# A change to a kernel

A Trainium2 kernel in Tile for eight cores. Each change is traced through the code before it is run; then its result is given, and at the end why.

## The inputs

From the reference program:

~~~python
kernel_name = 'mk_vit_tower_cls_d1_tok_img1024_r4_2f946e'
~~~

The reference program's inputs, by name, type and shape, before any split over the cores:

~~~text
x: bfloat16 [64, 3, 96, 96]
cls_tok: bfloat16 [1, 1, 256]
L0_tok_W: bfloat16 [768, 256]
L0_tok_b: bfloat16 [256]
L0_attn_norm1_w: bfloat16 [256]
L0_attn_norm1_b: bfloat16 [256]
L0_attn_wq: bfloat16 [256, 256]
L0_attn_bq: bfloat16 [256]
L0_attn_wk: bfloat16 [256, 256]
L0_attn_bk: bfloat16 [256]
L0_attn_wv: bfloat16 [256, 256]
L0_attn_bv: bfloat16 [256]
L0_attn_wg: bfloat16 [256, 256]
L0_attn_bg: bfloat16 [256]
L0_attn_wo: bfloat16 [256, 256]
L0_attn_bo: bfloat16 [256]
L0_attn_gn_w: bfloat16 [256]
L0_attn_gn_b: bfloat16 [256]
L0_attn_norm2_w: bfloat16 [256]
L0_attn_norm2_b: bfloat16 [256]
L0_attn_w_in: bfloat16 [256, 1364]
L0_attn_b_in: bfloat16 [1364]
L0_attn_w_out: bfloat16 [682, 256]
L0_attn_b_out: bfloat16 [256]
L0_ffn_gate_w: bfloat16 [64, 256]
L0_ffn_gate_bias: bfloat16 [64]
L0_ffn_eg_w: bfloat16 [64, 128, 256]
L0_ffn_eu_w: bfloat16 [64, 128, 256]
L0_ffn_ed_w: bfloat16 [64, 256, 128]
L0_ffn_sg_w: bfloat16 [256, 256]
L0_ffn_su_w: bfloat16 [256, 256]
L0_ffn_sd_w: bfloat16 [256, 256]
~~~

## The kernel

This version passes the check below. Parts that the changes do not touch are left out, as marked.

~~~python
import numpy as np
from concourse import bass, mybir
BF, F16, F32 = mybir.dt.bfloat16, mybir.dt.float16, mybir.dt.float32
ACT = mybir.ActivationFunctionType
ALU = mybir.AluOpType
AX = mybir.AxisListType
EPS = 1e-5
TILES = [(0, 111), (112, 111), (224, 74)]
FCH = [(j * 128, min(128, 682 - j * 128)) for j in range(6)]
T = 298
def input_shard_spec():
    ax = ("core_a", "core_b", "hbm")
    return {"x": (ax, None, None, None), "L0_ffn_eg_w": (ax, None, None), "L0_ffn_eu_w": (ax, None, None),
            "L0_ffn_ed_w": (ax, None, None)}
def _consts():
    import ml_dtypes
    ident = np.eye(128, dtype=np.float32)
    gamma = 1.0 - 2.0 ** (-5.0 - np.arange(16))
    tok = np.arange(111)
    img, pos = tok // 37, tok % 37
    diff = pos[None, :] - pos[:, None]
    ok = (img[None, :] == img[:, None]) & (diff >= 0)
    D = np.zeros((128, 4, 2, 2, 111), np.float32)
    for r in range(4):
        for ch in range(2):
            for par in range(2):
                h = ch * 8 + r * 2 + par
                D[:111, r, ch, par, :] = np.where(ok, 0.25 * gamma[h] ** np.maximum(diff, 0), 0.0)
    ind = np.zeros((2, 111), np.float32)
    ind[0, pos == 0] = 1.0
    ind[1, pos != 0] = 1.0
    par = np.zeros((128, 2), np.float32)
    p = np.arange(128)
    par[(p // 16) % 2 == 0, 0] = 1.0
    par[(p // 16) % 2 == 1, 1] = 1.0
    bf = ml_dtypes.bfloat16
    e64 = np.arange(64, dtype=np.float32)
    slot = e64 % 8 // 2 * 16 + e64 // 8 * 2 + e64 % 2
    lists = np.zeros((128, 130), np.float32)
    lists[:64] = np.concatenate([(slot[:, None] > slot[None, :]).astype(np.float32), np.ones((64, 64), np.float32), slot[:, None],
                                 slot[:, None]], 1)
    fl = np.zeros((128, 68), np.float32)
    fl[:64, 0:64] = e64[None, :]
    fl[:64, 64] = e64
    fl[:, 65:67] = par
    indp = np.zeros((128, 176), np.float32)
    indp[0, 112:] = slot + 1.0
    indp[:2, :111] = ind
    raw = lambda a, dt: np.ascontiguousarray(a.astype(dt)).view(np.uint16)
    blob = np.concatenate([raw(ident, bf), raw(ident, np.float16), raw(lists, bf), raw(indp, bf), raw(fl, np.float32)], 1)
    return dict(blob=blob.view(bf), D=D.reshape(128, -1).astype(np.float16))
def kernel(tc, ins, outs):
    nc = tc.nc
    out = outs[0]
    C = {k: nc.inline_tensor(v, name="cst_" + k) for k, v in _consts().items()}
    w = {k.replace("L0_attn_", "").replace("L0_ffn_", "").replace("L0_", ""): v for k, v in ins.items()}
    from contextlib import ExitStack
    ENG = mybir.EngineType
    I32 = mybir.dt.int32
    with ExitStack() as es:
        cp = es.enter_context(tc.tile_pool(name="const", bufs=1))
        sp = es.enter_context(tc.tile_pool(name="work", bufs=1))
        dp = es.enter_context(tc.tile_pool(name="dram", bufs=1, space=bass.MemoryType.DRAM))
        def load(eng, shape, src, name, dt=BF):
            t = cp.tile(shape, dt, name=name)
            eng.dma_start(out=t[:], in_=src)
            return t
        epst = cp.tile([128, 2], F32, name="epst")
        nc.vector.memset(epst[:, 0:1], EPS)
        nc.vector.memset(epst[:, 1:2], EPS * EPS)
        zero = cp.tile([128, 256], BF, name="zero")
        nc.vector.memset(zero[:], 0.0)
        xs = cp.tile([96, 3, 8, 96], BF, name="xs", tag="xs")
        xv = w["x"].rearrange("b c (g py) w -> c b g (py w)", py=8)
        blob = cp.tile([128, 698], BF, name="blob")
        tokw = cp.tile([128, 6, 256], BF, name="tokw")
        tv = w["tok_W"].rearrange("(k p) e -> p k e", p=128)
        for c in range(3):
            nc.sync.dma_start(out=xs[:, c].rearrange("p py w -> p (py w)"), in_=xv[c])
            if c == 0:
                nc.sync.dma_start(out=blob[:, 0:698], in_=C["blob"][:, :])
        nc.sync.dma_start(out=tokw[:], in_=tv)
        identb, identh = blob[:, 0:128], blob[:, 128:256].bitcast(F16)
        lists, ind = blob[0:64, 256:386], blob[0:2, 386:498]
        slotrow, iot, par = blob[0:1, 498:562], blob[0:64, 562:692].bitcast(F32), blob[:, 692:696].bitcast(F32)
        clsb = cp.tile([2, 256], BF, name="clsb")
        nc.sync.dma_start(out=clsb[0:1, :], in_=w["cls_tok"].rearrange("a b e -> (a b) e"))
        nc.sync.dma_start(out=clsb[1:2, :], in_=w["tok_b"][None, :])
        vecs = [cp.tile([32, 128], BF, name=f"vecs{a}") for a in range(2)]
        for t in vecs:
            nc.gpsimd.memset(t[:], 0.0)
        VI = {}
# ... lines 93 to 102 left out
        for k, off in (("bu", 0), ("bgg", 682)):
            nc.gpsimd.dma_start(out=vecs[1][row:row + 5, :], in_=w["b_in"][off:off + 640].rearrange("(a p) -> a p", p=128))
            nc.gpsimd.dma_start(out=vecs[1][row + 5:row + 6, 0:42], in_=w["b_in"][off + 640:off + 682][None, :])
            VI[k] = 32 + row
            row += 6
        rows = cp.tile([1, 3, 256], BF, name="rows")
        W = {}
        wen = cp.tile([128, 8, 3, 256], BF, name="wen", tag="big")
        def load_experts(a, b):
            nc.sync.dma_start(out=wen[:, a:b, 0, :], in_=w["eg_w"][a:b].rearrange("l i h -> i l h"))
            nc.sync.dma_start(out=wen[:, a:b, 1, :], in_=w["eu_w"][a:b].rearrange("l i h -> i l h"))
            nc.sync.dma_start(out=wen[:, a:b, 2, :], in_=w["ed_w"][a:b].rearrange("l (p k) i -> p l (k i)", k=2))
        W["wv"] = load(nc.sync, [128, 2, 256], w["wv"].rearrange("(k p) e -> p k e", p=128), "wv")
        load_experts(0, 2)
        for k in ["wq", "wk", "wg"]:
            W[k] = load(nc.sync, [128, 2, 256], w[k].rearrange("(k p) e -> p k e", p=128), k)
        nc.sync.dma_start(out=rows[:, 0, :], in_=w["bv"][None, :])
        load_experts(2, 4)
        Dm = load(nc.sync, [128, 4, 444], C["D"][:, :].rearrange("p (r f) -> p r f", r=4), "Dm", F16)
        load_experts(4, 8)
        W["wo"] = load(nc.sync, [128, 2, 256], w["wo"].rearrange("(k p) e -> p k e", p=128), "wo")
        nc.sync.dma_start(out=rows[:, 1, :], in_=w["bo"][None, :])
        w_in = load(nc.sync, [128, 2, 1364], w["w_in"].rearrange("(k p) e -> p k e", p=128), "w_in")
        w_out = cp.tile([128, 6, 256], BF, name="w_out")
        nc.sync.dma_start(out=w_out[:, 0:5, :], in_=w["w_out"][0:640, :].rearrange("(k p) e -> p k e", p=128))
        nc.sync.dma_start(out=w_out[0:42, 5, :], in_=w["w_out"][640:682, :])
        nc.sync.dma_start(out=rows[:, 2, :], in_=w["b_out"][None, :])
        gw = load(nc.sync, [64, 256], w["gate_w"][:, :], "gw")
        gbias = cp.tile([128, 64], BF, name="gbias")
        nc.sync.dma_start(out=gbias[:], in_=w["gate_bias"][None, :].broadcast_to([128, 64]))
        wsn = cp.tile([128, 2, 3, 256], BF, name="wsn")
        nc.sync.dma_start(out=wsn[:, :, 0, :], in_=w["sg_w"].rearrange("(c p) h -> p c h", p=128))
        nc.sync.dma_start(out=wsn[:, :, 1, :], in_=w["su_w"].rearrange("(c p) h -> p c h", p=128))
        for c in range(2):
            nc.sync.dma_start(out=wsn[:, c, 2, :].rearrange("p (k i) -> p k i", k=2),
                              in_=w["sd_w"][:, c * 128:c * 128 + 128].rearrange("(p k) i -> p k i", k=2))
        pinned = cp.tile([1, 1], F32, name="pinned")
        onesr = cp.tile([1, 128], BF, name="onesr")
        nc.gpsimd.memset(onesr[:], 1.0)
        def pin(func, dep):
            nc.scalar.activation(pinned[:], dep, func, bias=epst[0:1, 0:1], scale=0.0)
        pin(ACT.Sqrt, epst[0:1, 0:1])
        V = lambda k, j=0: vec[VI[k] // 32][:, VI[k] % 32 + j:VI[k] % 32 + j + 1]
        with tc.tile_pool(name="psA", bufs=2, space=bass.MemoryType.PSUM) as ps, \
                tc.tile_pool(name="psS", bufs=1, space=bass.MemoryType.PSUM) as psS, \
                tc.tile_pool(name="wk", bufs=2) as wk:
            def padded(name, width=T):
                t = sp.tile([128, 2, width], F16, name=name)
                nc.gpsimd.memset(t[:, :, 111:112], 0.0)
                nc.gpsimd.memset(t[:, :, 223:224], 0.0)
                return t
            pT = sp.tile([128, 6, 8, 37], BF, name="pT")
            nc.vector.memset(pT[:, :, :, 0:1], 0.0)
            xnT, x2T, xT = padded("xnT"), padded("x2T"), padded("xT")
            sTp = [cp.tile([128, 4, 462], F16, name="sT0"), sp.tile([128, 4, 462], F16, name="sT1")]
            for t in sTp:
                nc.gpsimd.memset(t[:, :, 444:462], 0.0)
            comb = sp.tile([128, 3, 64], F16, name="comb")
            nc.gpsimd.memset(comb[:], 0.0)
            onec = cp.tile([128, 1], F16, name="onec")
            nc.gpsimd.memset(onec[:], 1.0)
            lst = sp.tile([1, 72], I32, name="lst")
            nc.gpsimd.memset(lst[:], 0)
            wsT = sp.tile([128, 2, 6, 128], BF, name="wsT")
            weT = sp.tile([128, 8, 6, 128], BF, name="weT")
            wall = dp.tile([4, 8, 2, 128, 768], BF, name="wall")
            mvs = [sp.tile([128, 3, 2], F32, name=f"mv{i}") for i in range(2)]
            for t in mvs:
                nc.vector.memset(t[:], 1.0)
            vec = [None, None]
            def rsqrt(dst, src, tmp):
                nc.vector.tensor_scalar(dst.bitcast(I32), src.bitcast(I32), -0.5, float(0x5F3759DF), op0=ALU.mult, op1=ALU.add)
                for _ in range(2):
                    nc.vector.scalar_tensor_tensor(tmp, dst, -0.5, dst, op0=ALU.mult, op1=ALU.mult)
                    nc.vector.tensor_tensor(tmp, tmp, src, op=ALU.mult)
                    nc.vector.scalar_tensor_tensor(dst, tmp, 1.5, dst, op0=ALU.add, op1=ALU.mult)
            def prep_out(wp, dst, e1):
                e1(dst[:, 0:4], wp[:, 0:4])
                e1(dst[:, 4:6].rearrange("p a f -> p (a f)").rearrange("p (h k) -> p k h", k=2), wp[:, 4:6])
            def prep_in(src, tag):
                wp = (psS if tag[0] == "S" else ps).tile([128, 6, 128], BF, tag=tag, name="wp")
                sv = src.rearrange("p a f -> p (a f)")
                for b in range(6):
                    nc.tensor.transpose(wp[:, b, :], sv[:, b * 128:b * 128 + 128], identb[:])
                return wp
            def prep(src, dst, tag, e1):
                prep_out(prep_in(src, tag), dst, e1)
            ac, vc = nc.scalar.copy, nc.vector.tensor_copy
            es2 = es.enter_context(ExitStack())
            cc = es2.enter_context(tc.collective(replica_groups=[list(range(8))], shared_outs=[wall[:]], sems=1))
            (recv,) = cc.sems
            def send(pc):
                cc.remote_dma_broadcast_einops(wall[pc], weT[:, 2 * pc:2 * pc + 2].rearrange("p l a f -> p l (a f)"),
                                               remote_sem=recv, repeat="R p l f -> S R l p f")
            def tr2(z, n):
                tp = [ps.tile([128, 112], F16, tag="AB"[ch], name="p" + "AB"[ch]) for ch in range(2)]
                for ch in range(2):
                    nc.tensor.transpose(tp[ch][:, :n], z[:n, ch * 128:(ch + 1) * 128], identh[0:n, 0:n])
                return tp
            def warm(k):
                for _ in range(k):
                    nc.tensor.matmul(dummy[:], zero[:, 0:128], zero[:], start=True, stop=True)
            def warm2(k):
                for j in range(k):
                    d = ps.tile([128, 256], F32, tag="AB"[j % 2], name="p" + "AB"[j % 2])
                    nc.tensor.matmul(d[:], zero[:, 0:128], zero[:], start=True, stop=True)
            def affine(tp, n, t0, dst, kw, kb):
                nc.scalar.activation(dst[:, 0, t0:t0 + n], tp[0][:, :n], ACT.Identity, bias=V(kb, 0), scale=V(kw, 0))
                nc.vector.tensor_scalar(dst[:, 1, t0:t0 + n], tp[1][:, :n], V(kw, 1), V(kb, 1), op0=ALU.mult, op1=ALU.add)
            def vec_prep(a):
                vps = ps.tile([128, 32], BF, tag="A", name="pA")
                nc.tensor.transpose(vps[:], vecs[a][:], identb[0:32, 0:32])
                vec[a] = cp.tile([128, 32], F32, name=f"vec{a}")
                vc(vec[a][:], vps[:])
            man = es2.enter_context(tc.manual_schedule(engines={ENG.PE, ENG.DVE, ENG.Activation, ENG.Pool}))
            dummy = psS.tile([128, 256], F32, tag="S3", name="dummy")
            warm(11)
            xr = sp.tile([96, 3, 6, 8, 16], BF, name="xr")
            hp = [psS.tile([128, 256], F32, tag=f"S{i}", name=f"hp{i}") for i in range(3)]
            pv = pT[:].rearrange("p k b t -> p k (b t)")
            h = [sp.tile([128, 256], F32, name=f"h{i}") for i in range(3)]
            x0 = [sp.tile([128, 256], F32, name=f"x0{i}") for i in range(3)]
            def patch_in(c):
                vc(xr[:, c], xs[:, c].rearrange("p py (gw px) -> p gw py px", px=16))
                pp = ps.tile([128, 6, 96], BF, tag="A", name="pA")
                for g in range(6):
                    nc.tensor.transpose(pp[:, g, :], xr[:, c, g].rearrange("p py px -> p (py px)"), identb[0:96, 0:96])
                return pp
            def patch_out(c, pp):
                for half in range(2):
                    dst = pT[:, c * 2 + half, :, 1:37].rearrange("p b (gh gw) -> p gw b gh", gw=6)
                    src = pp[:].rearrange("p gw (b gh ph) -> p ph gw b gh", b=8, gh=6)[:, half]
                    (vc if c == 1 else ac)(dst, src)
            def embed(i, kc):
                t0, n = TILES[i]
                nc.tensor.matmul(hp[i][:n], pv[:, kc, i * 111:i * 111 + n], tokw[:, kc, :], start=kc == 0, stop=False)
# ... lines 239 to 249 left out
            wvc = cp.tile([128, 2, 256], F16, name="wvc")
            mwv = cp.tile([128, 32], F32, name="mwv")
            bvc = cp.tile([1, 256], F16, name="bvc")
            mbv = cp.tile([1, 16], F32, name="mbv")
# ... lines 254 to 258 left out
            rsx = [sp.tile([128, 1], F32, name=f"rsx{i}") for i in range(3)]
            mv1, zs, rz = [], [], []
            for i, (t0, n) in enumerate(TILES):
# ... lines 262 to 264 left out
                st = wk.tile([128, 6], F32, tag="st")
                mv = sp.tile([128, 2], F32, name=f"mvx{i}")
                r2 = sp.tile([128, 1], F32, name=f"rsz{i}")
# ... lines 268 to 273 left out
            def ln1z(i):
                n = TILES[i][1]
                nc.vector.reciprocal(rz[i][:n], rz[i][:n])
                z = wk.tile([128, 256], F16, tag="z", name="z")
                nc.vector.tensor_scalar(z[:n], hp[i][:n], mv1[i][:n, 0:1], rz[i][:n], op0=ALU.subtract, op1=ALU.mult)
                return tr2(z, n)
            dummy = psS.tile([128, 256], F32, tag="S3", name="dummy1")
            vec_prep(0)
            bkm = cp.tile([128, 2], F32, name="bkm")
            bkm0 = cp.tile([128, 2], F32, name="bkm0")
# ... lines 284 to 303 left out
            def x0f(i):
                n = TILES[i][1]
                nc.gpsimd.tensor_scalar(x0[i][:n], h[i][:n], mv1[i][:n, 0:1], rsx[i][:n], op0=ALU.subtract, op1=ALU.mult)
            x0f(0)
            qT = sp.tile([128, 2, T], F16, name="qT")
            kT = [sp.tile([128, 2, T], F16, name=f"kT{j}") for j in range(2)]
            gate = sp.tile([128, 2, T], F16, name="gate")
            gatew = sp.tile([128, 2, T], F16, name="gatew")
            gateb = sp.tile([128, 2, T], F16, name="gateb")
            def pr(wm, ch, tag):
                p = ps.tile([128, T], F32, tag=tag, name="p" + tag)
                for k in range(2):
                    nc.tensor.matmul(p[:], W[wm][:, k, ch * 128:ch * 128 + 128], xnT[:, k, :], start=k == 0, stop=k == 1)
                return p
            def vproj(i, tag, e):
                t0, n = TILES[i]
                vp = ps.tile([128, 256], F32, tag=tag, name="p" + tag)
                for k in range(2):
                    nc.tensor.matmul(vp[:n], xnT[:, k, t0:t0 + n], wvc[:, k, :], start=k == 0, stop=False)
                nc.tensor.matmul(vp[:n], onesr[:, :n], bvc[:], start=False, stop=True)
                v = sp.tile([128, 256], F16, name=f"v{i}")
                e(v[:n], vp[:n])
                return v
# ... lines 327 to 359 left out
            gb32 = cp.tile([128, 64], F32, name="gb32")
# ... lines 361 to 365 left out
            def scores(i, rows):
                t0, n = TILES[i]
                for r in rows:
                    t = psS.tile([128, 4, 111], F32, tag=f"S{r}", name="sps")
                    for ch in range(2):
                        for j in range(2):
                            nc.tensor.matmul(t[:n, ch * 2 + j, :n], kT[j][r * 32:r * 32 + 32, ch, t0:t0 + n],
                                             qT[r * 32:r * 32 + 32, ch, t0:t0 + n], start=True, stop=True)
                    sps[i, r] = t
            q3 = lambda a, n: a.rearrange("p (a q) -> p a q", a=4)[:, :, :n]
            def raw(i, r):
                n = TILES[i][1]
                t = wk.tile([128, 444], F16, tag="raw", name="raw")
                ac(q3(t[:n], n), sps[i, r][:n, :, :n])
                raws[i, r] = t
            def mask(i, r):
                n = TILES[i][1]
                src = q3(raws[i, r][:n], n) if r % 2 else sps[i, r][:n, :, :n]
                nc.vector.tensor_tensor(q3(sTp[i % 2][:n, r, 0:444], n), src, q3(Dm[:n, r, :], n), op=ALU.mult)
            def av(i):
                n = TILES[i][1]
                rp = rps[i] = ps.tile([128, 256], F32, tag="B", name="pB")
                for hd in range(16):
                    ch, r, j = hd // 8, (hd % 8) // 2, hd % 2
                    c0 = (ch * 2 + j) * 111
                    nc.tensor.matmul(rp[:, hd * 16:hd * 16 + 16], sTp[i % 2][:n, r, c0:c0 + 128], vs[i][:n, hd * 16:hd * 16 + 16],
                                     start=True, stop=True)
                sq = sqs[i] = wk.tile([128, 256], F32, tag="sq", name="sq")
                nc.scalar.activation(sq[:n], rp[:n], ACT.Square, scale=0.25)
            def proj0(i):
                t0, n = TILES[i]
                ap_ = aps[i] = ps.tile([128, 256], F32, tag="A", name="pA")
                for ch in range(2):
                    nc.tensor.matmul(ap_[:n], gateb[:, ch, t0:t0 + n], W["wo"][:, ch, :], start=ch == 0, stop=False)
                nc.tensor.matmul(ap_[:n], onesr[:, :n], rows[:, 1, :], start=False, stop=False)
            def red(i):
                n = TILES[i][1]
                var = vars_[i] = wk.tile([128, 16], F32, tag="var", name="var")
                nc.vector.tensor_reduce(var[:n], sqs[i][:n].rearrange("p (h d) -> p h d", d=16), AX.X, ALU.add)
                nc.scalar.activation(var[:n], var[:n], ACT.Sqrt, bias=epst[:n, 0:1])
            def gnm(i):
                n = TILES[i][1]
                var = vars_[i]
                nc.vector.reciprocal(var[:n], var[:n])
                gn = gns[i] = wk.tile([128, 256], F16, tag="z", name="gn")
                nc.vector.tensor_tensor(gn[:n].rearrange("p (h d) -> p h d", d=16), rps[i][:n].rearrange("p (h d) -> p h d", d=16),
                                        var[:n].unsqueeze(2).broadcast_to([n, 16, 16]), op=ALU.mult)
                tps[i] = tr2(gn, n)
            def mTf(i):
                t0, n = TILES[i]
                mT = wk.tile([128, 2, 111], F16, tag="mT")
                for ch in range(2):
                    nc.vector.tensor_tensor(mT[:, ch, :n], tps[i][ch][:, :n], gatew[:, ch, t0:t0 + n], op=ALU.mult)
                ap_ = aps[i]
                for ch in range(2):
                    nc.tensor.matmul(ap_[:n], mT[:, ch, :n], W["wo"][:, ch, :], start=False, stop=ch == 1)
            def ln2a(i):
                n = TILES[i][1]
                x1 = x1s[i] = wk.tile([128, 256], F32, tag="x1", name="x1")
                nc.vector.tensor_tensor(x1[:n], aps[i][:n], x0[i][:n], op=ALU.add)
                rr[i] = sp.tile([128, 256], F32, name=f"r1{i}")
                nc.gpsimd.tensor_tensor(rr[i][:n], x1[:n], h[i][:n], op=ALU.add)
                hi[i] = sp.tile([128, 256], F16, name=f"hi{i}")
                lo[i] = sp.tile([128, 256], F16, name=f"lo{i}")
                nc.gpsimd.tensor_copy(hi[i][:n], rr[i][:n])
                nc.gpsimd.tensor_tensor(lo[i][:n], rr[i][:n], hi[i][:n], op=ALU.subtract)
                st = wk.tile([128, 6], F32, tag="st")
                mv = wk.tile([128, 2], F32, tag="mv")
                rs = wk.tile([128, 1], F32, tag="rs")
# ... lines 435 to 440 left out
            def ln2z(i, mv, rs):
                t0, n = TILES[i]
                rq = wk.tile([128, 1], F32, tag="rq", name="rq")
                nc.vector.reciprocal(rq[:n], rs[:n])
                z = wk.tile([128, 256], F16, tag="z2", name="z2")
                if i == 2:
                    nc.vector.tensor_scalar(z[:n], x1s[i][:n], mv[:n, 0:1], rq[:n], op0=ALU.subtract, op1=ALU.mult)
                else:
                    nm = wk.tile([128, 1], F32, tag="nm")
                    nc.vector.scalar_tensor_tensor(nm[:n], mv[:n, 0:1], -1.0, rq[:n], op0=ALU.mult, op1=ALU.mult)
                    nc.scalar.activation(z[:n], x1s[i][:n], ACT.Identity, bias=nm[:n], scale=rq[:n])
                return z
            def ln2t(i, z):
                tps[i] = tr2(z, TILES[i][1])
            def ln2c(i):
                t0, n = TILES[i]
                affine(tps[i], n, t0, x2T, "norm2_w", "norm2_b")
# ... lines 458 to 513 left out
            yp = [psS.tile([128, 256], F32, tag=f"S{i}", name=f"y{i}") for i in range(3)]
            def res(i):
                t0, n = TILES[i]
                nc.tensor.matmul(yp[i][:n], onesr[:, :n], rows[:, 2, :], start=True, stop=False, skip_group_check=True)
                for part in (hi, lo):
                    nc.tensor.matmul(yp[i][:n], identh[0:n, 0:n], part[i][:n], start=False, stop=False, skip_group_check=True)
# ... lines 520 to 530 left out
            gT = cp.tile([128, 2, 64], BF, name="gT")
            def ffn_down(j, f):
                fn = FCH[j][1]
                for i, (t0, n) in enumerate(TILES):
                    nc.tensor.matmul(yp[i][:n], f[:fn, t0:t0 + n], w_out[:fn, j, :], start=False, stop=j == 5, skip_group_check=True)
            fl = None
            for j, (f0, fn) in enumerate(FCH):
                up = ps.tile([128, T], F32, tag="A", name="pA")
                gp = ps.tile([128, T], F32, tag="B", name="pB")
                for k in range(2):
                    nc.tensor.matmul(up[:fn], w_in[:, k, f0:f0 + fn], x2T[:, k, :], start=k == 0, stop=k == 1)
                for k in range(2):
                    nc.tensor.matmul(gp[:fn], w_in[:, k, 682 + f0:682 + f0 + fn], x2T[:, k, :], start=k == 0, stop=k == 1)
                s = wk.tile([128, T], F16, tag="s")
                nc.scalar.activation(s[:fn], up[:fn], ACT.Silu, bias=V("bu", j)[:fn])
                f = wk.tile([128, T], F16, tag="f")
                nc.vector.scalar_tensor_tensor(f[:fn], gp[:fn], V("bgg", j)[:fn], s[:fn], op0=ALU.add, op1=ALU.mult)
                if j > 0:
                    ffn_down(j - 1, fl)
                if j == 1:
                    gps = psS.tile([128, 2, 64], BF, tag="S3", name="gps")
                    for ch in range(2):
                        nc.tensor.transpose(gps[:, ch, :], gw[:, ch * 128:(ch + 1) * 128], identb[0:64, 0:64])
                    vc(gT[:], gps[:])
                if j == 5:
                    pin(ACT.Sqrt, s[0:1, 0:1])
                fl = f
            ffn_down(5, fl)
            lp = psS.tile([128, 3, 64], F32, tag="S3", name="lp")
            nc.vector.memset(lp[:], 0.0)
            mv3 = [sp.tile([128, 2], F32, name=f"mvy{i}") for i in range(3)]
            rs3 = [sp.tile([128, 1], F32, name=f"rsy{i}") for i in range(3)]
            def ln3s(i):
                n = TILES[i][1]
                st = wk.tile([128, 6], F32, tag="st", name="st")
                nc.vector.bn_stats(st[:n], yp[i][:n])
                nc.vector.bn_aggr(mv3[i][:n], st[:n])
                nc.scalar.activation(rs3[i][:n], mv3[i][:n, 1:2], ACT.Sqrt, bias=epst[:n, 0:1])
            def ln3z(i):
                n = TILES[i][1]
                rq = wk.tile([128, 1], F32, tag="rq", name="rq")
                nc.vector.reciprocal(rq[:n], rs3[i][:n])
                z = wk.tile([128, 256], F16, tag="z", name="z")
                if i > 0:
                    nc.vector.tensor_scalar(z[:n], yp[i][:n], mv3[i][:n, 0:1], rq[:n], op0=ALU.subtract, op1=ALU.mult)
                else:
                    nm = wk.tile([128, 1], F32, tag="nm", name="nm")
                    nc.vector.scalar_tensor_tensor(nm[:n], mv3[i][:n, 0:1], -1.0, rq[:n], op0=ALU.mult, op1=ALU.mult)
                    nc.scalar.activation(z[:n], yp[i][:n], ACT.Identity, bias=nm[:n], scale=rq[:n])
                return z
            def ln3t(i, tp):
                t0, n = TILES[i]
                for ch in range(2):
                    vc(xT[:, ch, t0:t0 + n], tp[ch][:, :n])
                for ch in range(2):
                    nc.tensor.matmul(lp[:n, i, :], xT[:, ch, t0:t0 + n], gT[:, ch, :], start=ch == 0, stop=ch == 1)
            sc = sp.tile([128, 3, 64], F32, name="sc")
            gs = sp.tile([128, 3, 8], F32, name="gs")
            m8 = sp.tile([128, 3, 8], F32, name="m8")
            t8 = sp.tile([128, 3, 8], F32, name="t8")
            cw = sp.tile([128, 3, 64], F16, name="cw")
            e8 = lambda a: a.rearrange("p (g e) -> p g e", e=8)
            def route(i):
                nc.vector.scalar_tensor_tensor(sc[:, i], sc[:, i], 0.5, gb32[:], op0=ALU.mult, op1=ALU.add)
                nc.vector.tensor_reduce(gs[:, i], e8(sc[:, i]), AX.X, ALU.max)
            def route2(i):
                nc.vector.scalar_tensor_tensor(e8(sc[:, i]), gs[:, i].unsqueeze(2).broadcast_to([128, 8, 8]), m8[:, i, 3:4], e8(sc[:, i]),
                                               op0=ALU.is_ge, op1=ALU.mult)
            def tanh(i):
                nc.scalar.activation(sc[:, i], lp[:, i], ACT.Tanh, scale=0.5)
            def gu(wg):
                gp = ps.tile([128, T], F32, tag="A", name="pA")
                up = ps.tile([128, T], F32, tag="B", name="pB")
                for k in range(2):
                    nc.tensor.matmul(gp[:], wg(k), xT[:, k, 0:T], start=k == 0, stop=k == 1)
                for k in range(2):
                    nc.tensor.matmul(up[:], wg(2 + k), xT[:, k, 0:T], start=k == 0, stop=k == 1)
                s = wk.tile([128, T], F16, tag="s", name="s")
                nc.scalar.activation(s[:], gp[:], ACT.Silu)
                return s, up
            def down(m, wd, last=False):
                for i, (t0, n) in enumerate(TILES):
                    nc.tensor.matmul(yp[i][:n], m[:, t0:t0 + n], wd, start=False, stop=last, skip_group_check=True)
            def mx(i):
                nc.vector.max(m8[:, i], gs[:, i])
            def top(i):
                nc.vector.max(t8[:, i], sc[:, i])
            def sel(i):
                nc.vector.tensor_scalar(cw[:, i], sc[:, i], t8[:, i, 5:6], None, op0=ALU.is_ge)
# ... lines 620 to 636 left out
            for c in range(2):
                s, up = gu(lambda b, c=c: wsT[:, c, b, :])
                upc = wk.tile([128, T], F32, tag="upc", name="upc")
                ac(upc[:], up[:])
                m = wk.tile([128, T], F16, tag="ms", name="ms")
                nc.gpsimd.tensor_tensor(m[:], upc[:], s[:], op=ALU.mult)
                ms.append(m)
            def shared(c):
                down(ms[c], wsT[:, c, 4:6, :].rearrange("p a f -> p (a f)"))
# ... lines 646 to 658 left out
            sm = sp.tile([128, 3], F32, name="sm")
            nc.vector.tensor_reduce(sm[:, 0:2], t8[:, 0:2, 0:6], AX.X, ALU.add)
            sel(2)
            nc.vector.tensor_reduce(sm[:, 2:3], t8[:, 2, 0:6], AX.X, ALU.add)
            dummy = psS.tile([128, 256], F32, tag="S3", name="dummy4")
            warm(2)
            cnt = psS.tile([64, 68], F32, tag="S3", name="cnt")
            for i, (t0, n) in enumerate(TILES):
                nc.tensor.matmul(cnt[0:1, 0:64], onec[:n], cw[:n, i, :], start=i == 0, stop=i == 2)
            for i, (t0, n) in enumerate(TILES):
                nc.tensor.matmul(cnt[:, 64:65], cw[:n, i, :], onec[:n], start=i == 0, stop=i == 2)
            nc.vector.tensor_scalar(sm[:], sm[:], 1e-8, None, op0=ALU.add)
            rowv = sp.tile([1, 64], F32, name="rowv")
            top8 = sp.tile([1, 8], F32, name="top8")
            lstA = sp.tile([1, 8], I32, name="lstA")
            used = sp.tile([64, 1], BF, name="used")
            usedf = sp.tile([64, 1], F32, name="usedf")
            nc.vector.scalar_tensor_tensor(rowv[:], cnt[0:1, 0:64], 0.0, slotrow, op0=ALU.is_gt, op1=ALU.mult)
            nc.vector.tensor_scalar(used[:], cnt[:, 64:65], 0.0, None, op0=ALU.is_gt)
            nc.vector.max(top8[:], rowv[:])
            vc(usedf[:], used[:])
            nc.vector.tensor_scalar(lstA[:], top8[:], -1.0, 0.0, op0=ALU.add, op1=ALU.max)
            cq = psS.tile([64, 4], F32, tag="S3", name="cq")
            nc.tensor.matmul(cq[:, 0:1], lists[:, 0:64], used[:], start=True, stop=True)
            nc.tensor.matmul(cq[:, 1:2], lists[:, 64:128], used[:], start=True, stop=True)
            shared(0)
            warm2(2)
            nc.vector.reciprocal(sm[:], sm[:])
            t4 = sp.tile([64, 2], F32, name="t4")
            vc(t4[:], cq[:, 0:2])
            def combf(i):
                nc.vector.scalar_tensor_tensor(comb[:, i], cw[:, i], sm[:, i:i + 1], sc[:, i], op0=ALU.mult, op1=ALU.mult)
            oneh = sp.tile([64, 64], F16, name="oneh")
            combf(0)
            nc.vector.tensor_scalar(oneh[:], iot[:, 0:64], t4[:, 0:1], usedf[:], op0=ALU.is_equal, op1=ALU.mult)
            vc(lst[:, 0:1], t4[0:1, 1:2])
            combf(1)
            combf(2)
            lp_ = psS.tile([1, 64], F32, tag="S3", name="lp_")
            nc.tensor.matmul(lp_[:], lists[:, 128:129], oneh[:], start=True, stop=True)
            vc(lst[:, 4:68], lp_[:])
            shared(1)
            ctp = psS.tile([64, T], F16, tag="S3", name="ctp")
            for i, (t0, n) in enumerate(TILES):
                m = min(112, T - t0)
                nc.tensor.transpose(ctp[:, t0:t0 + m], comb[:m, i, :], identh[0:m, 0:m])
            combT = sp.tile([64, T], F16, name="combT")
            ac(combT[:], ctp[:])
            warm2(4)
            NS, NB = 12, 6
            cbs = [sp.tile([128, T], F16, name=f"cb{j}") for j in range(NS + NB)]
            cbk = lambda k: cbs[NS + k] if k < NB else cbs[k % NS]
            combS = sp.tile([64, T], F16, name="combS")
            combD = dp.tile([64, T], F16, name="combD")
            def cb_pe(k, e):
                cbp = ps.tile([128, T], F32, tag="AB"[k % 2], name="p" + "AB"[k % 2])
                nc.tensor.matmul(cbp[:], oneh[:, k:k + 1].broadcast_to([64, 128]), combT[:], start=True, stop=True)
                e(cbk(k)[:], cbp[:])
            cb_pe(0, vc)
            cb_pe(1, ac)
            csp = psS.tile([64, T], F32, tag="S3", name="csp")
            nc.tensor.matmul(csp[:], oneh[:], combT[:], start=True, stop=True)
            ac(combS[:], csp[:])
            for k in range(2, NB):
                cb_pe(k, ac if k % 2 else vc)
            cc.wait_inc(recv, 64, acquire=[wall[:]])
            mm = [sp.tile([128, T], F16, name=f"mm{j}") for j in range(4)]
            wsl = [sp.tile([128, 768], BF, name=f"wsl{j}") for j in range(NS)]
            wflat = wall[:].rearrange("c r l p f -> (c r l) p f")
            why = "the list holds numbers of experts, 0 to 63, and their count is 1 to 64"
            SP = [ENG.SP]
            total = nc.values_load(lst[0:1, 0:1], min_val=1, max_val=64, skip_runtime_bounds_check_because=why)
            def chunk(c, ids):
                if c % 2 == 0:
                    src = lstA[0:1, 2 * c:2 * c + 4] if c < 4 else lst[0:1, 4 + 2 * c:8 + 2 * c]
                    _, ids = nc.values_load_multi_w_load_instructions(src, engines=SP, min_val=0, max_val=63,
                                                                      skip_runtime_bounds_check_because=why)
                for k in (2 * c, 2 * c + 1):
                    nc.sync.dma_start(out=wsl[k % NS][:], in_=wflat[bass.ds(ids[k % 4], 1)].rearrange("e p f -> (e p) f"))
                for k in (2 * c, 2 * c + 1):
                    if k >= NB:
                        nc.sync.dma_start(out=cbk(k)[:], in_=combD[k:k + 1, :].broadcast_to([128, T]))
                for k in (2 * c, 2 * c + 1):
                    s, up = gu(lambda b: wsl[k % NS][:, b * 128:b * 128 + 128])
                    if k == 0:
                        nc.scalar.dma_start(out=combD[:], in_=combS[:])
                    uc = wk.tile([128, T], F16, tag="uc", name="uc")
                    nc.vector.tensor_tensor(uc[:], s[:], cbk(k)[:], op=ALU.mult)
                    if k >= 2:
                        down(mm[(k - 2) % 4], wsl[(k - 2) % NS][:, 512:768])
                    nc.vector.tensor_tensor(mm[k % 4][:], up[:], uc[:], op=ALU.mult)
                return ids
            def nest(c, ids):
                ids = chunk(c, ids)
                def end():
                    for k in (2 * c, 2 * c + 1):
                        down(mm[k % 4], wsl[k % NS][:, 512:768], last=k % 2 == 1)
                    for i, (t0, n) in enumerate(TILES):
                        (ac if i == 1 else vc)(fin[i][:n], yp[i][:n])
                if c == 31:
                    end()
                    return
                with tc.If(total <= 2 * (c + 1)) as cmp:
                    end()
                with cmp.Else():
                    nest(c + 1, ids)
            fin = [sp.tile([128, 256], BF, name=f"fin{i}") for i in range(3)]
            nest(0, None)
            es2.close()
        every = [cp.tile([128, 8, 256], BF, name=f"every{i}") for i in range(3)]
        ov = out.rearrange("(r i) n d -> (i n) r d", r=8)
        with tc.collective(replica_groups=[list(range(8))], shared_outs=[e[:] for e in every], sems=3) as c2:
            for i, (t0, n) in enumerate(TILES):
                c2.remote_dma_broadcast_einops(every[i][:n], fin[i][:n], remote_sem=c2.sems[i], repeat="R p f -> S p R f")
            for i, (t0, n) in enumerate(TILES):
                c2.wait_inc(c2.sems[i], 16, acquire=[every[i][:n]])
        for i, (t0, n) in enumerate(TILES):
            (nc.sync, nc.scalar, nc.sync)[i].dma_start(out=ov[i * 111:i * 111 + n], in_=every[i][:n])
~~~

## The check

Each version is built for the chip and then run in the instruction-level simulator with its race detector on. The run must end, and the outputs must be finite and agree with the reference within bounds. A version can fail by a data race, a semaphore race, a deadlock, NaN or inf, wrong values, a read of memory that it has not written, or a refusal by the build. The simulator fills memory that was never written with NaN and refuses most reads of bytes that still belong to an earlier tile. Tile gives a tile its slot at its first write; tiles of one tag take their slots in the order in which the code first writes them, while other ready work may be reordered; a deadlock over slots is found when the kernel is built. The race detector takes semaphore waits and drains, with what follows from them, as order. Queue order serves between TensorE's matmuls and transposes, except in the row-tile case below; on another engine it does not order a compute instruction's write after an earlier compute instruction's read, whatever the distance. It also counts as data races, when nothing orders them, two engines on one PSUM bank and 32-partition quadrant, reads included; two matmuls from different row tiles of one tiling mode into one bank and quadrant; and two Pool instructions in which different Q7 cores both read or both write the same 16 partitions, the cores being counted from each operand's start partition. A wait on an engine's compute instruction covers its earlier compute instructions. Most reads of SBUF or PSUM bytes last written under another tensor's name are refused, padding included.

## Change 1, to the kernel above

~~~diff
--- before.py
+++ after.py
@@ -44,11 +44,14 @@
     fl[:64, 64] = e64
     fl[:, 65:67] = par
     indp = np.zeros((128, 176), np.float32)
-    indp[0, 112:] = slot + 1.0
+    indp[0, 112:] = slot
     indp[:2, :111] = ind
+    tri = np.zeros((128, 160), np.float32)
+    tri[:, :128] = p[:, None] < p[None, :]
+    tri[:, 128:] = np.arange(1, 33)
     raw = lambda a, dt: np.ascontiguousarray(a.astype(dt)).view(np.uint16)
     blob = np.concatenate([raw(ident, bf), raw(ident, np.float16), raw(lists, bf), raw(indp, bf), raw(fl, np.float32)], 1)
-    return dict(blob=blob.view(bf), D=D.reshape(128, -1).astype(np.float16))
+    return dict(blob=blob.view(bf), D=D.reshape(128, -1).astype(np.float16), tri=tri.astype(np.float16))
 def kernel(tc, ins, outs):
     nc = tc.nc
     out = outs[0]
@@ -136,6 +139,7 @@
         for c in range(2):
             nc.sync.dma_start(out=wsn[:, c, 2, :].rearrange("p (k i) -> p k i", k=2),
                               in_=w["sd_w"][:, c * 128:c * 128 + 128].rearrange("(p k) i -> p k i", k=2))
+        tri = load(nc.sync, [128, 160], C["tri"][:, :], "tri", F16)
         pinned = cp.tile([1, 1], F32, name="pinned")
         onesr = cp.tile([1, 128], BF, name="onesr")
         nc.gpsimd.memset(onesr[:], 1.0)
@@ -161,6 +165,12 @@
             nc.gpsimd.memset(comb[:], 0.0)
             onec = cp.tile([128, 1], F16, name="onec")
             nc.gpsimd.memset(onec[:], 1.0)
+            c64 = cp.tile([128, 64], F16, name="c64")
+            nc.gpsimd.memset(c64[:], 64.0)
+            ones64 = cp.tile([64, 64], BF, name="ones64")
+            nc.gpsimd.memset(ones64[:], 1.0)
+            combT = sp.tile([64, 336], F16, name="combT")
+            nc.gpsimd.memset(combT[:, T:], 0.0)
             lst = sp.tile([1, 72], I32, name="lst")
             nc.gpsimd.memset(lst[:], 0)
             wsT = sp.tile([128, 2, 6, 128], BF, name="wsT")
@@ -566,11 +576,12 @@
                 nc.vector.bn_stats(st[:n], yp[i][:n])
                 nc.vector.bn_aggr(mv3[i][:n], st[:n])
                 nc.scalar.activation(rs3[i][:n], mv3[i][:n, 1:2], ACT.Sqrt, bias=epst[:n, 0:1])
+            zt = [None] * 3
             def ln3z(i):
                 n = TILES[i][1]
                 rq = wk.tile([128, 1], F32, tag="rq", name="rq")
                 nc.vector.reciprocal(rq[:n], rs3[i][:n])
-                z = wk.tile([128, 256], F16, tag="z", name="z")
+                z = zt[i] = sp.tile([128, 256], F16, name=f"zt{i}")
                 if i > 0:
                     nc.vector.tensor_scalar(z[:n], yp[i][:n], mv3[i][:n, 0:1], rq[:n], op0=ALU.subtract, op1=ALU.mult)
                 else:
@@ -662,48 +673,62 @@
             nc.vector.tensor_reduce(sm[:, 2:3], t8[:, 2, 0:6], AX.X, ALU.add)
             dummy = psS.tile([128, 256], F32, tag="S3", name="dummy4")
             warm(2)
-            cnt = psS.tile([64, 68], F32, tag="S3", name="cnt")
+            vk = psS.tile([64, 68], F32, tag="S3", name="vk")
+            nc.tensor.matmul(vk[:, 0:64], onesr[:, 0:64], slotrow, start=True, stop=False)
             for i, (t0, n) in enumerate(TILES):
-                nc.tensor.matmul(cnt[0:1, 0:64], onec[:n], cw[:n, i, :], start=i == 0, stop=i == 2)
+                nc.tensor.matmul(vk[:, 0:64], c64[:n], cw[:n, i, :], start=False, stop=i == 2)
+            nc.tensor.matmul(vk[:, 64:65], slotrow, onesr[:, 0:1], start=True, stop=False)
             for i, (t0, n) in enumerate(TILES):
-                nc.tensor.matmul(cnt[:, 64:65], cw[:n, i, :], onec[:n], start=i == 0, stop=i == 2)
+                nc.tensor.matmul(vk[:, 64:65], cw[:n, i, :], c64[:n, 0:1], start=False, stop=i == 2)
             nc.vector.tensor_scalar(sm[:], sm[:], 1e-8, None, op0=ALU.add)
-            rowv = sp.tile([1, 64], F32, name="rowv")
             top8 = sp.tile([1, 8], F32, name="top8")
+            topi = sp.tile([1, 8], I32, name="topi")
             lstA = sp.tile([1, 8], I32, name="lstA")
-            used = sp.tile([64, 1], BF, name="used")
-            usedf = sp.tile([64, 1], F32, name="usedf")
-            nc.vector.scalar_tensor_tensor(rowv[:], cnt[0:1, 0:64], 0.0, slotrow, op0=ALU.is_gt, op1=ALU.mult)
-            nc.vector.tensor_scalar(used[:], cnt[:, 64:65], 0.0, None, op0=ALU.is_gt)
-            nc.vector.max(top8[:], rowv[:])
-            vc(usedf[:], used[:])
-            nc.vector.tensor_scalar(lstA[:], top8[:], -1.0, 0.0, op0=ALU.add, op1=ALU.max)
+            lstR = sp.tile([1, 8], I32, name="lstR")
+            vcol = sp.tile([64, 1], F32, name="vcol")
+            urf = sp.tile([64, 2], F32, name="urf")
+            ur = sp.tile([64, 2], BF, name="ur")
+            rank = sp.tile([64, 1], F32, name="rank")
+            gtm = sp.tile([64, 64], F32, name="gtm")
+            nc.vector.max(top8[:], vk[0:1, 0:64])
+            vc(vcol[:], vk[:, 64:65])
+            vc(topi[:], top8[:])
+            nc.vector.tensor_scalar(urf[:, 0:1], vcol[:], 64.0, None, op0=ALU.is_ge)
+            nc.vector.tensor_scalar(lstA[:], topi[:], 63, None, op0=ALU.bitwise_and)
+            nc.vector.scalar_tensor_tensor(urf[:, 1:2], vcol[:], 64.0 * 33, urf[:, 0:1], op0=ALU.is_lt, op1=ALU.mult)
+            nc.vector.scalar_tensor_tensor(gtm[:], vk[:, 0:64], vcol[:], ones64[:], op0=ALU.is_gt, op1=ALU.mult, accum_out=rank[:])
+            vc(ur[:], urf[:])
             cq = psS.tile([64, 4], F32, tag="S3", name="cq")
-            nc.tensor.matmul(cq[:, 0:1], lists[:, 0:64], used[:], start=True, stop=True)
-            nc.tensor.matmul(cq[:, 1:2], lists[:, 64:128], used[:], start=True, stop=True)
+            nc.tensor.matmul(cq[:, 0:2], lists[:, 64:128], ur[:], start=True, stop=True)
             shared(0)
             warm2(2)
+            oneh = sp.tile([64, 72], F16, name="oneh")
             nc.vector.reciprocal(sm[:], sm[:])
-            t4 = sp.tile([64, 2], F32, name="t4")
-            vc(t4[:], cq[:, 0:2])
+            t4 = sp.tile([64, 4], F32, name="t4")
+            nc.vector.tensor_scalar(t4[:, 0:1], cq[:, 0:1], -1.0, None, op0=ALU.add)
+            nc.vector.tensor_scalar(t4[:, 1:2], cq[:, 1:2], -1.0, -8.0, op0=ALU.mult, op1=ALU.max)
+            oneh8 = sp.tile([64, 8], F16, name="oneh8")
+            nc.vector.tensor_scalar(oneh8[:], iot[:, 0:8], rank[:], t4[:, 0:1], op0=ALU.add, op1=ALU.is_equal)
             def combf(i):
                 nc.vector.scalar_tensor_tensor(comb[:, i], cw[:, i], sm[:, i:i + 1], sc[:, i], op0=ALU.mult, op1=ALU.mult)
-            oneh = sp.tile([64, 64], F16, name="oneh")
+            nc.vector.scalar_tensor_tensor(t4[:, 2:3], t4[:, 0:1], 1.0, t4[:, 1:2], op0=ALU.add, op1=ALU.add)
+            nc.vector.tensor_scalar(oneh[:, 64:72], oneh8[:], urf[:, 1:2], None, op0=ALU.mult)
+            nc.vector.tensor_scalar(t4[:, 3:4], rank[:], t4[:, 2:3], None, op0=ALU.is_lt)
+            vc(lst[:, 0:1], t4[0:1, 2:3])
+            nc.vector.tensor_scalar(oneh[:, 0:64], iot[:, 0:64], rank[:], t4[:, 3:4], op0=ALU.is_equal, op1=ALU.mult)
             combf(0)
-            nc.vector.tensor_scalar(oneh[:], iot[:, 0:64], t4[:, 0:1], usedf[:], op0=ALU.is_equal, op1=ALU.mult)
-            vc(lst[:, 0:1], t4[0:1, 1:2])
             combf(1)
+            lp_ = psS.tile([1, 72], F32, tag="S3", name="lp_")
+            nc.tensor.matmul(lp_[:], lists[:, 128:129], oneh[:], start=True, stop=True)
+            vc(lstR[:], lp_[:, 64:72])
+            vc(lst[:, 4:68], lp_[:, 0:64])
             combf(2)
-            lp_ = psS.tile([1, 64], F32, tag="S3", name="lp_")
-            nc.tensor.matmul(lp_[:], lists[:, 128:129], oneh[:], start=True, stop=True)
-            vc(lst[:, 4:68], lp_[:])
             shared(1)
             ctp = psS.tile([64, T], F16, tag="S3", name="ctp")
             for i, (t0, n) in enumerate(TILES):
                 m = min(112, T - t0)
                 nc.tensor.transpose(ctp[:, t0:t0 + m], comb[:m, i, :], identh[0:m, 0:m])
-            combT = sp.tile([64, T], F16, name="combT")
-            ac(combT[:], ctp[:])
+            ac(combT[:, 0:T], ctp[:])
             warm2(4)
             NS, NB = 12, 6
             cbs = [sp.tile([128, T], F16, name=f"cb{j}") for j in range(NS + NB)]
@@ -712,22 +737,95 @@
             combD = dp.tile([64, T], F16, name="combD")
             def cb_pe(k, e):
                 cbp = ps.tile([128, T], F32, tag="AB"[k % 2], name="p" + "AB"[k % 2])
-                nc.tensor.matmul(cbp[:], oneh[:, k:k + 1].broadcast_to([64, 128]), combT[:], start=True, stop=True)
+                nc.tensor.matmul(cbp[:], oneh[:, k:k + 1].broadcast_to([64, 128]), combT[:, 0:T], start=True, stop=True)
                 e(cbk(k)[:], cbp[:])
-            cb_pe(0, vc)
+            clp = psS.tile([111, 3, 8], F32, tag="S3", name="clp")
+            for i, (t0, n) in enumerate(TILES):
+                nc.tensor.matmul(clp[:, i, :], combT[:, t0:t0 + 111], oneh[:, 64:72], start=True, stop=True)
+            c8 = sp.tile([111, 3, 8], F16, name="c8")
+            sel8 = sp.tile([111, 3, 8], F16, name="sel8")
+            nc.vector.tensor_scalar(sel8[:], clp[:], 0.0, None, op0=ALU.not_equal)
+            vc(c8[:], clp[:])
+            cb_pe(0, ac)
             cb_pe(1, ac)
-            csp = psS.tile([64, T], F32, tag="S3", name="csp")
-            nc.tensor.matmul(csp[:], oneh[:], combT[:], start=True, stop=True)
-            ac(combS[:], csp[:])
-            for k in range(2, NB):
-                cb_pe(k, ac if k % 2 else vc)
+            rl8 = sp.tile([111, 3, 8], F16, name="rl8")
+            P = [sp.tile([111, 8, 32], F16, name=f"P{i}") for i in range(3)]
+            Pw = [sp.tile([111, 8, 32], F16, name=f"Pw{i}") for i in range(3)]
+            wide = lambda a: a.unsqueeze(2).broadcast_to([111, 8, 32])
+            cols = lambda a, g: a[:, 4 * g:4 * g + 4, :].rearrange("p e c -> p (e c)")
+            xgs = [sp.tile([128, 2, 128], F16, name=f"xgs{g}") for g in range(2)]
+            wts = [sp.tile([128, 3, 111], F16, name=f"wts{g}") for g in range(2)]
+            mgs = [sp.tile([128, 128], F16, name=f"mgs{g}") for g in range(2)]
+            ogs = [sp.tile([128, 256], F16, name=f"ogs{g}") for g in range(2)]
+            rw = [sp.tile([128, 768], BF, name=f"rw{j}") for j in range(8)]
+            def picks():
+                rk8 = psS.tile([111, 3, 8], F32, tag="S3", name="rk8")
+                for i in range(3):
+                    for j in range(i):
+                        nc.tensor.matmul(rk8[:, i, :], onec[0:111].broadcast_to([111, 111]), sel8[:, j, :], start=j == 0, stop=False)
+                    nc.tensor.matmul(rk8[:, i, :], tri[0:111, 0:111], sel8[:, i, :], start=i == 0, stop=True)
+                nc.vector.scalar_tensor_tensor(rl8[:], rk8[:], 1.0, sel8[:], op0=ALU.add, op1=ALU.mult)
+                for i in range(3):
+                    nc.vector.tensor_tensor(P[i][:], wide(rl8[:, i, :]), tri[0:111, 128:160].unsqueeze(1).broadcast_to([111, 8, 32]),
+                                            op=ALU.is_equal)
+                csp = psS.tile([64, T], F32, tag="S3", name="csp")
+                nc.tensor.matmul(csp[:], oneh[:, 0:64], combT[:, 0:T], start=True, stop=True)
+                ac(combS[:], csp[:])
+            def gather(g):
+                xg = ps.tile([128, 2, 128], F32, tag="AB"[g], name="p" + "AB"[g])
+                for hf in range(2):
+                    for i, (t0, n) in enumerate(TILES):
+                        nc.tensor.matmul(xg[:, hf, :], zt[i][:n, hf * 128:hf * 128 + 128], cols(P[i][:n], g), start=i == 0, stop=i == 2)
+                ac(xgs[g][:], xg[:])
+            def weigh():
+                for i in range(3):
+                    nc.vector.tensor_tensor(Pw[i][:], P[i][:], wide(c8[:, i, :]), op=ALU.mult)
+            def turn(g):
+                wp = ps.tile([128, 3, 112], F16, tag="AB"[g], name="p" + "AB"[g])
+                for i in range(3):
+                    nc.tensor.transpose(wp[:, i, 0:111], cols(Pw[i], g), identh[0:111, 0:111])
+                ac(wts[g][:], wp[:, :, 0:111])
+            def pgu(g):
+                gp = ps.tile([128, 128], F32, tag="A", name="pA")
+                up = ps.tile([128, 128], F32, tag="B", name="pB")
+                for o, b0 in ((gp, 0), (up, 2)):
+                    for j in range(4):
+                        for k in range(2):
+                            nc.tensor.matmul(o[:, 32 * j:32 * j + 32], rw[4 * g + j][:, (b0 + k) * 128:(b0 + k) * 128 + 128],
+                                             xgs[g][:, k, 32 * j:32 * j + 32], start=k == 0, stop=k == 1)
+                s = wk.tile([128, 128], F16, tag="sg", name="sg")
+                nc.scalar.activation(s[:], gp[:], ACT.Silu)
+                nc.vector.tensor_tensor(mgs[g][:], up[:], s[:], op=ALU.mult)
+            def pdown(g):
+                op = ps.tile([128, 256], F32, tag="AB"[g], name="p" + "AB"[g])
+                for j in range(4):
+                    nc.tensor.matmul(op[32 * j:32 * j + 32, :], mgs[g][:, 32 * j:32 * j + 32], rw[4 * g + j][:, 512:768], start=True, stop=True)
+                ac(ogs[g][:], op[:])
+            def scatter(g):
+                for i, (t0, n) in enumerate(TILES):
+                    nc.tensor.matmul(yp[i][:n], wts[g][:, i, :n], ogs[g][:], start=False, stop=False, skip_group_check=True)
+            stages = {1: [picks],
+                      2: [lambda: gather(0), weigh, lambda: gather(1), lambda: cb_pe(2, ac), lambda: cb_pe(3, ac), lambda: turn(0), lambda: pgu(0)],
+                      3: [lambda: pdown(0), lambda: cb_pe(4, ac), lambda: cb_pe(5, ac)],
+                      4: [lambda: scatter(0), lambda: turn(1), lambda: pgu(1)],
+                      5: [lambda: pdown(1)],
+                      6: [lambda: scatter(1)]}
+            def run(a, b):
+                for k in range(a, b):
+                    for f in stages.get(k, []):
+                        f()
             cc.wait_inc(recv, 64, acquire=[wall[:]])
             mm = [sp.tile([128, T], F16, name=f"mm{j}") for j in range(4)]
             wsl = [sp.tile([128, 768], BF, name=f"wsl{j}") for j in range(NS)]
             wflat = wall[:].rearrange("c r l p f -> (c r l) p f")
             why = "the list holds numbers of experts, 0 to 63, and their count is 1 to 64"
             SP = [ENG.SP]
-            total = nc.values_load(lst[0:1, 0:1], min_val=1, max_val=64, skip_runtime_bounds_check_because=why)
+            total = nc.values_load(lst[0:1, 0:1], min_val=0, max_val=64, skip_runtime_bounds_check_because=why)
+            def rare(q):
+                _, ids = nc.values_load_multi_w_load_instructions(lstR[0:1, 4 * q:4 * q + 4], engines=SP, min_val=0, max_val=63,
+                                                                  skip_runtime_bounds_check_because=why)
+                for j in range(4):
+                    nc.sync.dma_start(out=rw[4 * q + j][:], in_=wflat[bass.ds(ids[j], 1)].rearrange("e p f -> (e p) f"))
             def chunk(c, ids):
                 if c % 2 == 0:
                     src = lstA[0:1, 2 * c:2 * c + 4] if c < 4 else lst[0:1, 4 + 2 * c:8 + 2 * c]
@@ -738,9 +836,12 @@
                 for k in (2 * c, 2 * c + 1):
                     if k >= NB:
                         nc.sync.dma_start(out=cbk(k)[:], in_=combD[k:k + 1, :].broadcast_to([128, T]))
+                if c < 2:
+                    rare(c)
                 for k in (2 * c, 2 * c + 1):
+                    run(k, k + 1)
                     s, up = gu(lambda b: wsl[k % NS][:, b * 128:b * 128 + 128])
-                    if k == 0:
+                    if k == 1:
                         nc.scalar.dma_start(out=combD[:], in_=combS[:])
                     uc = wk.tile([128, T], F16, tag="uc", name="uc")
                     nc.vector.tensor_tensor(uc[:], s[:], cbk(k)[:], op=ALU.mult)
@@ -751,6 +852,9 @@
             def nest(c, ids):
                 ids = chunk(c, ids)
                 def end():
+                    if c == 0:
+                        rare(1)
+                    run(2 * c + 2, 7)
                     for k in (2 * c, 2 * c + 1):
                         down(mm[k % 4], wsl[k % NS][:, 512:768], last=k % 2 == 1)
                     for i, (t0, n) in enumerate(TILES):
~~~

### Trace

1. Hunks in order.
 - `slotrow` loses its +1. A constant `tri` (prefix matrix plus 1..32) and its SBUF tile are added.
 - New tiles: `c64`, `ones64`, and `combT` moved up to [64, 336] with a tail memset.
 - `ln3z` writes z into kept tiles `zt[i]`.
 - `cnt` becomes `vk` (tag S3). The list is ordered by count, with new `urf`, `ur`, `rank`, `gtm`, `lstR`. `oneh` has 72 columns and `t4` has 4.
 - `clp` and `rk8` join S3, and `csp` moves into `picks`. Tiles `P`, `Pw`, `xgs`, `wts`, `mgs`, `ogs`, `rw` and tag `sg` are new.
 - `total` may be 0. `rare`, `run` and `stages` enter `chunk` and `end`, and the `combD` store moves from k=0 to k=1.

2. Is `vk` right? `onesr[:, 0:64]` by `slotrow` gives slot_e in every row, and `c64[:n]` by `cw` adds 64 times the count. With 296 tokens the largest value is 64·296+63 = 19007, exact in fp32. Column 64 is a second group in the same bank. Its start clears has_written bits, and the Trainium skill's PSUM page says bits, not data, are cleared. The first group is closed by `stop=i == 2`, so its sums stand.

3. Does the changed `slotrow` agree with the decoding? `top8` holds the eight largest values, `topi` the integers, and `bitwise_and` 63 leaves the slot, since 64·count has zero low bits. Slots are a permutation of 0..63, so values are distinct and `rank` is a strict order. `max` reads PSUM on DVE, which is legal. `gtm` has one PSUM tensor, `vk`, and one SBUF tensor, `ones64`.

4. `rank` comes from `accum_out` of a scalar_tensor_tensor whose elements are 0 or 1. A sum gives the number of larger values. The printed text does not state the reduction; nothing printed contradicts a sum. This stays a small residual risk.

5. Counts: `urf` 0 is v ≥ 64 (used); `urf` 1 is v < 2112, so count ≤ 32, and used. `cq` against all-ones `lists[:, 64:128]` gives U and R. Then `t4` is U−1, max(−R, −8), U−min(R,8), and rank < total. `oneh8[e, j]` is j+rank = U−1, the j-th rarest used expert, masked by the rare flag. Rare experts occupy the highest used ranks, so exactly min(R,8) columns are set and the dense list takes ranks 0..total−1. No expert is doubled or lost.

6. Lists: for k < 8, `lstA` is rank order, matching `oneh` column k. For k ≥ 8, `lst[4+k]` comes from `lp_`. With total odd, or 0, the extra column of `oneh` is zero, so `cbk(k)` is zero and finite weights contribute nothing. `lstR` is zero for an unfilled place. All ids lie in 0..63.

7. Are all columns of `combT` written? The transposes write 0..111, 112..223 and 224..297, and the memset writes 298..335. `clp` reads 0..110, 112..222 and 224..334. Padding column 111 and column 223 are skipped, and tile 2's rows 74..110 see zeros. The question closes at `nc.gpsimd.memset(combT[:, T:], 0.0)`.

8. Does a rare expert overflow 32 places? `sel8` is nonzero only where `cw` was 1 (comb has the factor `cw`), so at most 32 tokens. `rk8[:, 2]` runs j=0 with start, j=1, then `tri` with start False, stop True: earlier tiles' totals plus the strict prefix. `tri[k, m]` = k < m is the lhsT orientation wanted. `rl8` is 1..32, or 0, and `P` matches 1..32. Values are exact in fp16.

9. Gather: `zt[i][:n, 128 cols]` as lhsT and `P` [n,128] as rhs give [128,128], features by places. `ln3t` copies the transposed z unchanged into `xT`, so gathered columns equal the columns that `gu` uses. The lines calling `ln3z` are left out; its printed body writes `zt[i][:n]`, and the reads stay inside n.

10. `turn`: fp16 transposes of 111 columns into width 112. The skill's PSUM page warns that an odd count zeroes the next half-word; here that is padding column 111 of each i. Starts are 224 bytes apart, so word aligned. `ac` copies 0:111 only.

11. `pgu`: each 32-column group closes before the next starts, so clearing the bank's bits does no harm. Gate and up are in separate tiles, read by ACT and DVE respectively. `pdown`: K=128, M=32, outputs at 0/32/64/96, so these are column tiles of one row group in different quadrants. The TensorE page allows these start partitions, and no row tiles differ. A start there clears only its own quadrant.

12. `scatter`: lhsT `wts[g][:, i, :n]` is [128, n], rhs [128, 256], adding to `yp` with start False. Weights enter once, through `Pw`; `mgs` is unweighted, as it must be. `end` calls `run(2 * c + 2, 7)` before the stopping `down`.

13. Stage trips. c=0 traces stages 0 and 1; if ending, `rare(1)` then stages 2..6. c=1 loads `rare(1)` and runs 2 and 3; ending there runs 4..6. c=2 runs 4 and 5; ending runs 6. c=3 runs 6; ending gives range(8,7), empty. Every path runs each stage once. `rw[0..3]` is loaded at c=0 and `rw[4..7]` before stage 4. `cb_pe(2)` and `cb_pe(3)` come at k=2 before use, and 4 and 5 at k=3.

14. `combS` is written by `picks` at k=1, and the `combD` store follows in the same trip. The first `combD` read is c=3 (k=6). Is the moved store late? No: it is still in unconditional chunk 0.

15. S3 order is vk, cq, lp_, ctp, clp, rk8, csp with one slot. Every reader is written in the code before the next tile's first write: `gtm` before cq, both `t4` reads before lp_, `lstR`/`lst` before ctp, `combT` copy before clp, `sel8` and `c8` before rk8, `rl8` before csp. A and B tiles are likewise copied out, so no cycle appears in program order.

16. PSUM bank sharing: might `max` read `vk` while PE writes column 64? It is traced after all those matmuls, and same-bank pairs of two engines are serialized by Tile. `clp` is read by DVE alone. New DVE operands start at partition 0, so quadrants agree.

17. Space: `rw` adds 12 KiB and the rest about 8 KiB. The full total cannot be formed, since lines are left out; the visible tiles are well short of 208 KiB.

18. No fault follows from the printed lines. The riskiest new reads are the padded `combT` slices, closed by the tail memset, and the stage-4 read of `rw[4..7]`, closed by `rare(1)` in chunk 1 or in `end`. Left-over doubt lies in `accum_out` and the integer immediate of `bitwise_and`. The forecast is a pass.

Verdict before the run: it passes the check (chance of passing: 77 in 100).

### Result

The version passed the check.

## Why change 1 passed

A near version read memory that it had not written, or went out of bounds:

~~~text
concourse.bass_interp.WorkerFailure: Worker process crashed during simulation: 3 (exit code 1), 4 (exit code 1), 7 (exit code 1), 8 (exit code 1)
Worker 3 raised RuntimeError: Attempt to read data for sbuf tensor combS_1128 (id: 204) accessed memory that's uninitialized
(The other workers' errors are in this exception's `raised`, and on stderr.)
~~~

From that version to this one:

~~~diff
--- before.py
+++ after.py
@@ -842,5 +842,5 @@
                     run(k, k + 1)
                     s, up = gu(lambda b: wsl[k % NS][:, b * 128:b * 128 + 128])
-                    if k == 0:
+                    if k == 1:
                         nc.scalar.dma_start(out=combD[:], in_=combS[:])
                     uc = wk.tile([128, T], F16, tag="uc", name="uc")
~~~

The near version broke at the `combD` store. Change 1 moves the only write of `combS`, `ac(combS[:], csp[:])`, from before `nest` into `picks`, and `stages` gives `picks` to key 1. In `chunk`, `run(k, k + 1)` finds nothing for k=0, since `stages.get(0, [])` is empty, and at k=1 it runs `picks`. The line `if k == 1:` stands after that call, so `nc.scalar.dma_start(out=combD[:], in_=combS[:])` is traced after the write.

The near version differs only in `if k == 0:`. There the store is traced one trip before `picks`, so no write precedes the read for Tile to order it after. Its message names this tensor: `combS_1128` "accessed memory that's uninitialized". In the kernel before the change, k=0 was sound because `ac(combS[:], csp[:])` came before `nest`.

The later store still precedes its readers. k=1 is in chunk 0, which is unconditional, and `combD` is first read when `k >= NB`, at k=6 in chunk 3. The deciding rule comes from the message and the code: a read must be traced after the write of its bytes.

On a chip. No chip run of this version is shown, and a pass in the simulator leaves that open.

The trace in hindsight. The forecast was right. Step 14 decided it: it places `picks` at k=1 and the store "follows in the same trip". Step 17 is false in its number: "the rest about 8 KiB". `zt`, `P` and `Pw` take 4,608 bytes, `xgs`, `wts`, `mgs`, `ogs` and `sg` 4,404, and the constants, `gtm` and small tiles bring the net to about 9.7 KiB beside the 12 KiB of `rw`. The build accepted the space. The pass also settles, in the simulator only, the doubts about `accum_out` in step 4 and the `bitwise_and` immediate. Step 9 rested partly on left-out lines that call `ln3z`.

To carry over. When a tile's only write moves into a later stage of an unrolled schedule, check at which trip that stage runs, that each reader is traced after it, and that the reader's own consumers still come later.
